# A change to a kernel

A Trainium2 kernel in raw Bass. Each change is traced through the code before it is run; then its result is given, and at the end why.

## The inputs

The reference program's inputs, by name, type and shape:

~~~text
L0_attn_x: float32 [8, 256, 128]
L0_attn_Wq: float32 [128, 128]
L0_attn_bq: float32 [128]
L0_attn_Wkd: float32 [128, 64]
L0_attn_bkd: float32 [64]
L0_attn_Wku: float32 [32, 256]
L0_attn_bku: float32 [256]
L0_attn_Wo: float32 [128, 128]
L0_attn_bo: float32 [128]
L0_ffn_shared_w1: float32 [512, 128]
L0_ffn_shared_b1: float32 [512]
L0_ffn_shared_w2: float32 [128, 512]
L0_ffn_shared_b2: float32 [128]
L0_ffn_router_w: float32 [8, 128]
L0_ffn_router_b: float32 [8]
L0_ffn_spec_w1: float32 [8, 512, 128]
L0_ffn_spec_b1: float32 [8, 512]
L0_ffn_spec_w2: float32 [8, 128, 512]
L0_ffn_spec_b2: float32 [8, 128]
L0_c: float32 [8, 128]
L0_wmod: float32 [128, 768]
L1_attn_alpha: float32 [1, 1, 128]
L1_attn_fc_w: float32 [128, 128]
L1_attn_fc_b: float32 [128]
L1_attn_fc_r_w: float32 [128, 128]
L1_attn_fc_r_b: float32 [128]
L1_attn_fc_i_w: float32 [128, 128]
L1_attn_fc_i_b: float32 [128]
L1_attn_fc_gate_w: float32 [128, 128]
L1_attn_fc_gate_b: float32 [128]
L1_attn_norm_w: float32 [128]
L1_attn_norm2_w: float32 [128]
L1_attn_mlp_gate_w: float32 [384, 128]
L1_attn_mlp_gate_b: float32 [384]
L1_attn_mlp_fc_w: float32 [384, 128]
L1_attn_mlp_fc_b: float32 [384]
L1_attn_out_w: float32 [128, 384]
L1_attn_out_b: float32 [128]
L1_ffn_Wg: float32 [128, 8]
L1_ffn_W1: float32 [8, 128, 256]
L1_ffn_W3: float32 [8, 128, 256]
L1_ffn_W2: float32 [8, 256, 128]
L1_c: float32 [8, 128]
L1_wmod: float32 [128, 768]
~~~

## The kernel

This version passes the check below. Parts that the changes do not touch are left out, as marked.

~~~python
import concourse.bass as bass
from concourse import mybir
from contextlib import ExitStack
TOK, D, BATCHES, SEQ = 2048, 128, 8, 256
BLK, NBLK = 512, 4
HEADS, HD, GROUPS = 16, 8, 4
UNITS = BATCHES * GROUPS
E0, F0 = 9, 512
E1, F1 = 8, 256
SCALE = HD ** -0.5
MASKED = -1e30
VECS = dict(bo=1, bq=4, bk=4, q_sign=1, q_keep=1, k_sign=1, k_keep=1, b1=4 * E0, pb=4, gb=3, fb=3,
            outb=1, alpha=1, norm=1, norm2=1, bkd=1, c=16, prio=8)
MATS = dict(wkd=64, wq=512, wo=512, router=8, wg=8, l1=4 * 128 + 3 * 384)
def columns(widths):
    at, out = 0, {}
    for name, width in widths.items():
        out[name] = at
        at += width
    return out, at
VAT, VN = columns(VECS)
MAT_AT, MN = columns(MATS)
def build(nc, xT, wmod, vecs, mats, kmats, rows, b2, w0, w1, comb0, comb1, outT):
    f32, r32, bf16 = mybir.dt.float32, mybir.dt.float32r, mybir.dt.bfloat16
    ALU, ACT, AX = mybir.AluOpType, mybir.ActivationFunctionType, mybir.AxisListType
    ctx = ExitStack()
    with ctx:
        def sb(name, shape, dt=f32):
            return ctx.enter_context(nc.sbuf_tensor(name, shape, dt))
        def sem(name):
            return ctx.enter_context(nc.semaphore(name))
        def f(ap):
            return ap.bitcast(f32)
        def blk(tile, t, n=BLK):
            return tile[:, t * n:(t + 1) * n]
        X = sb("X", [128, TOK])
        HN = sb("HN", [128, TOK])
        HH = sb("HH", [128, TOK], r32)
        HL = sb("HL", [128, TOK], r32)
        XC = sb("XC", [128, TOK])
        STAT = sb("STAT", [128, TOK])
        AR = sb("AR", [128, 17408])
        RA = sb("RA", [128, 8192], r32)
        WS = sb("WS", [128, 1024])
        WH = sb("WH", [128, 2, 1024], r32)
        WL = sb("WL", [128, 2, 1024], r32)
        V = sb("V", [128, VN])
        M = sb("M", [128, MN])
        LH = sb("LH", [128, MATS["l1"]], r32)
        LL = sb("LL", [128, MATS["l1"]], r32)
        KM = sb("KM", [64, 640])
        ROWS = sb("ROWS", [128, 136])
        B2 = sb("B2", [E0, 128])
        MOD = sb("MOD", [128, 2, 6, 8])
        MC = sb("MC", [128, 2, 2, 8])
        GS = sb("GS", [128, 2, 2, 8])
        GA = sb("GA", [128, 2, 2, 8])
        MG = sb("MG", [128, 2, 2, 8])
        BI = sb("BI", [128, 2, 4])
        SC = sb("SC", [128, 16])
        CON = sb("CON", [128, 4])
        OND = sb("OND", [128, 128])
        IDF = sb("IDF", [128, 128])
        IDB = sb("IDB", [128, 128], bf16)
        MQ = sb("MQ", [128, 256])
        MKK = sb("MKK", [128, 128], bf16)
        SP = sb("SP", [128, 4])
        PS = ctx.enter_context(nc.psum_tensor("PS", [128, 8, 512], f32))
        def vec(name, i=0):
            return V[:, VAT[name] + i:VAT[name] + i + 1]
        def mat(name, i=0, n=128):
            return M[:, MAT_AT[name] + i * n:MAT_AT[name] + (i + 1) * n]
        WMOD = AR[:, 0:1536]
        ON = AR[:, 0:8192].rearrange("p (g n) -> p g n", g=4)
        LAT = AR[0:64, 8192:10240]
        VALL = AR[:, 10240:12288].rearrange("p (i c) -> p i c", i=16)
        PR = AR[:, 12288:15360].rearrange("p (r j n) -> p r j n", r=2, j=4)
        VX = AR[:, 15360:17408].rearrange("p (b k n) -> p b k n", b=2, k=2)
        QKX = RA[:, 0:2048].rearrange("p (g k n) -> p g k n", g=4, k=2)
        QX, KX = QKX[:, :, 0, :], QKX[:, :, 1, :]
        QM = RA[:, 2048:2560].rearrange("p (r n) -> p r n", r=2)
        QKR = RA[:, 2560:3072].rearrange("p (k n) -> p k n", k=2)
        MASKED_S = STAT[:, 0:1024].rearrange("p (q j n) -> p q j n", q=2, j=2)
        QKT = sb("QKT", [128, 2, 256])
        KEPT = sb("KEPT", [128, 2, 4])
        SIGNED = sb("SIGNED", [128, 2, 4])
        NM = sb("NM", [128, 8])
        MP = sb("MP", [128, 2, 128], r32)
        OT = sb("OT", [128, 2, 256])
        SU = sb("SU", [128, 2, 256])
        G = AR[:, 0:2048].rearrange("p (c n) -> p c n", c=4)
        SG = AR[:, 2048:3072].rearrange("p (c n) -> p c n", c=2)
        YW = AR[:, 3072:4096].rearrange("p (r n) -> p r n", r=2)
        ACC = AR[:, 4096:6144]
        WB = AR[:, 6144:10240].rearrange("p (r n) -> p r n", r=2)
        CT = AR[:, 10240:12288]
        GH = RA[:, 0:4096].rearrange("p (r c n) -> p r c n", r=2, c=4)
        GL = RA[:, 4096:8192].rearrange("p (r c n) -> p r c n", r=2, c=4)
        R_, I_, GATE, HS, A_, SA = (AR[:, 2048 * i:2048 * (i + 1)] for i in range(6))
        H2 = AR[:, 12288:14336]
        GG = AR[:, 14336:15872].rearrange("p (c n) -> p c n", c=3)
        PF = AR[:, 15872:17408].rearrange("p (c n) -> p c n", c=3)
        RT = {n: AR[:, 12288 + 128 * i:12416 + 128 * i].rearrange("p (i e) -> p i e", e=8)
              for i, n in enumerate(("lg", "e", "k1", "k2", "e2", "w"))}
        RM = {n: sb("RM_" + n, [128, 16]) for n in ("m", "m1", "km1", "m2", "km2", "den")}
        COMB = sb("COMB", [128, 16, E0])
# ... lines 107 to 131 left out
        def moe_sems(n):
            names = ("logits", "lg", "exps", "rstep", "comb", "combT", "ct", "stored", "b2_psum", "acc_init",
                     "w_in", "split", "wb_in0", "wb_in1", "h", "act", "prod", "gh", "lo", "y", "ymul", "acc")
            return {k: sem(f"moe{n}_{k}") for k in names}
        moe = [moe_sems(0), moe_sems(1)]
        block = ctx.enter_context(nc.Block())
        def values_of(b0, kt, a, b):
            return VX[:, b0 % 2, kt, :].rearrange("p (h c) -> p h c", c=32)[:, :, a:b]
        def centred(k):
            return {0: 0, 1: 1, 2: 2, 5: 3}[k]
        turns = [(2, 0), (2, 1), (3, 0), (2, 2), (3, 1), (2, 3), (3, 2), (3, 3)]
        def norm_at(k, t):
            return 8 + turns.index((k, t)) if k in (2, 3) else 4 * k + t
        projected = [(p, t) for t in range(NBLK) for p in (0, 1, 3)] + [(2, t) for t in range(NBLK)]
        def evacuated(i):
            return sum(p != 3 for p, _ in projected[:i + 1])
        def variance_bank(k, t):
            return 6 + t % 2 if k == 4 else 4 + norm_at(k, t) % 2
        def split_at(k):
            return {1: 0, 3: 1, 4: 2, 5: 3}[k]
        @block.sync
        def _(sp):
# ... lines 154 to 160 left out
            sp.dma_start(B2[:, :], b2).then_inc(in_rows, 16)
            for n, (w, comb, ne, width) in enumerate(((w0, comb0, E0, 1024), (w1, comb1, E1, 768))):
                s = moe[n]
                for e in range(2):
                    if e == 1:
                        sp.wait_ge(s["split"], 2)
                    elif n == 1:
                        sp.wait_ge(moe[0]["split"], 2 * E0)
                    sp.dma_start(WS[:, 0:width], w[e, :, :]).then_inc(s["w_in"], 16)
                sp.wait_ge(s["ct"], 4)
                sp.dma_start(comb, CT[0:ne, :]).then_inc(s["stored"], 16)
                sp.wait_ge(s["stored"], 16)
                for e in range(2):
                    sp.dma_start(WB[:, e, :], comb[e:e + 1, :].to_broadcast([128, TOK])).then_inc(s[f"wb_in{e}"], 16)
                def later(e, slot):
                    sp.wait_ge(s["split"], 2 * e)
                    sp.dma_start(WS[:, 0:width], w[bass.ds(e, 1), :, :].rearrange("a p n -> p (a n)")).then_inc(s["w_in"], 16)
                    sp.wait_ge(s["ymul"], 4 * e - 4)
                    sp.dma_start(WB[:, slot, :], comb[bass.ds(e, 1), :].to_broadcast([128, TOK])).then_inc(s[f"wb_in{slot}"], 16)
                with sp.Fori(0, 3) as it:
                    for u in range(2):
                        later(2 * it + 2 + u, u)
                if ne == 9:
                    later(8, 0)
            for t in range(NBLK):
# ... lines 186 to 188 left out
        @block.gpsimd
        def _(gp):
            gp.memset(CON[:, 0:1], 1e-5).then_inc(const_done, 1)
            gp.memset(CON[:, 1:2], 1e-6).then_inc(const_done, 1)
            gp.memset(CON[:, 2:3], 1.0).then_inc(const_done, 1)
            gp.memset(OND[:, :], 1.0 / D).then_inc(const_done, 1)
            for m in (IDF, IDB, MQ, MKK, MP):
                gp.memset(f(m[:]) if m is MP else m[:], 0.0).then_inc(ident_done, 1)
            gp.wait_ge(ident_done, 5)
            for m in (IDF, IDB):
                gp.affine_select(out=m[:, :], in_=m[:, :], compare_op=ALU.not_equal, fill=1.0, base=0,
                                 pattern=[[-1, 128]], channel_multiplier=1).then_inc(ident_done, 1)
            gp.affine_select(out=MQ[:, 128:256], in_=MQ[:, 128:256], compare_op=ALU.is_ge, fill=MASKED, base=0,
                             pattern=[[-1, 128]], channel_multiplier=1).then_inc(ident_done, 1)
            gp.affine_select(out=MKK[:, :], in_=MKK[:, :], compare_op=ALU.is_ge, fill=MASKED, base=0,
                             pattern=[[1, 128]], channel_multiplier=-1).then_inc(ident_done, 1)
            for b0 in range(2):
                gp.memset(VX[:, b0, :, :], 0.0).then_inc(ones_done, 1)
            gp.wait_ge(ones_done, 2)
            for b0 in range(2):
                for kt in range(2):
                    gp.memset(values_of(b0, kt, 16, 24), 1.0).then_inc(ones_done, 1)
            gp.wait_ge(in_mats, 16)
            lm = M[:, MAT_AT["l1"]:MAT_AT["l1"] + MATS["l1"]]
            gp.tensor_scalar(LH[:, :], lm, 1.0, 0.0, ALU.mult, ALU.add).then_inc(l1_split, 1)
            gp.wait_ge(l1_split, 1)
            gp.tensor_tensor(out=LL[:, :], in0=lm, in1=f(LH[:, :]), op=ALU.subtract).then_inc(l1_split, 1)
            def split_weights(n, e, slot, width):
                s = moe[n]
                gp.tensor_scalar(WH[:, slot, 0:width], WS[:, 0:width], 1.0, 0.0, ALU.mult, ALU.add)\
                  .then_inc(s["split"], 1)
                gp.wait_ge(s["split"], 2 * e + 1)
                gp.tensor_tensor(out=WL[:, slot, 0:width], in0=WS[:, 0:width], in1=f(WH[:, slot, 0:width]),
                                 op=ALU.subtract).then_inc(s["split"], 1)
            def split_hidden(k, src, t):
                if k in (3, 4):
                    gp.wait_ge(nrm_done, norm_at(k, t) + 1)
                else:
                    gp.wait_ge(hn_done, 8 * centred(k) + 2 * t + 2)
                gp.tensor_scalar(blk(HH, t), blk(src, t), 1.0, 0.0, ALU.mult, ALU.add).then_inc(hh_done, 1)
            def experts(n, ne, width):
                s = moe[n]
                def acc(m, t, e=None):
                    gp.wait_ge(s["ymul"], m + 1)
                    if e is not None:
                        gp.wait_ge(s["w_in"], 16 * (e + 1))
                        gp.wait_ge(s["y"], m + 3)
                    if not isinstance(m, int) or m > 0:
                        gp.wait_ge(s["acc"], m)
                    gp.tensor_tensor(out=blk(ACC, t), in0=blk(ACC, t), in1=YW[:, t % 2, :], op=ALU.add)\
                      .then_inc(s["acc"], 1)
                gp.wait_ge(s["acc_init"], 4)
                for m in range(8):
                    acc(m, m % 4, 2 + m // 4 if m % 4 == 1 else None)
                    if m % 4 == 1:
                        split_weights(n, 2 + m // 4, m // 4, width)
                with gp.Fori(1, 3) as it:
                    for u in range(8):
                        acc(8 * it + u, u % 4, 2 * it + 2 + u // 4 if u % 4 == 1 else None)
                        if u % 4 == 1:
                            split_weights(n, 2 * it + 2 + u // 4, u // 4, width)
                for m in range(24, 4 * ne):
                    acc(m, m % 4, 8 if m == 25 and ne == 9 else None)
                    if m == 25 and ne == 9:
                        split_weights(n, 8, 0, width)
            def join(n):
                gp.wait_ge(qk_evac, 4 * n + 4)
                if n >= 4:
                    gp.wait_ge(st_done, 2 * n - 6)
                gp.tensor_tensor(out=QKX[:, n % 4, :, :], in0=QKT[:, :, :], in1=f(QKR), op=ALU.add)\
                  .then_inc(qx_ready, 2)
            for n in range(3):
                join(n)
            for n in range(UNITS):
                if n + 3 < UNITS:
                    join(n + 3)
            gp.wait_ge(moe[0]["w_in"], 16)
            split_weights(0, 0, 0, 1024)
            for t in range(NBLK):
                split_hidden(1, HN, t)
            for c in range(4):
                gp.wait_ge(moe[0]["act"], 2 * (c + 1))
                gp.tensor_tensor(out=GL[:, 0, c, :], in0=G[:, c, :], in1=f(GH[:, 0, c, :]), op=ALU.subtract)\
                  .then_inc(moe[0]["lo"], 1)
            gp.wait_ge(moe[0]["w_in"], 32)
            split_weights(0, 1, 1, 1024)
            experts(0, E0, 1024)
            gp.wait_ge(moe[0]["y"], 4 * E0)
            for e in range(2):
                gp.wait_ge(moe[1]["w_in"], 16 * (e + 1))
                split_weights(1, e, e, 768)
            for t in range(NBLK):
                split_hidden(3, XC, t)
            for t in range(NBLK):
                split_hidden(4, XC, t)
            for t in range(NBLK):
                for c in range(3):
                    i = 3 * t + c
                    gp.wait_ge(pf_done, i + 1)
                    if t >= 2:
                        gp.wait_ge(z_psum, t - 1)
                    gp.tensor_scalar(GH[:, t % 2, c, :], PF[:, c, :], 1.0, 0.0, ALU.mult, ALU.add)\
                      .then_inc(ph_done, 1)
            for t in range(NBLK):
                split_hidden(5, HN, t)
            gp.wait_ge(x_upd, 12)
            gp.memset(ACC, 0.0).then_inc(moe[1]["acc_init"], 4)
            experts(1, E1, 768)
        @block.scalar
        def _(act):
            def square(k, src, t):
                if k in (0, 1, 2, 5):
                    act.wait_ge(cen_done, 4 * centred(k) + t + 1)
                elif k == 3:
                    act.wait_ge(hn_done, 16 + 2 * t + 2)
                else:
                    act.wait_ge(hs2_done, t + 1)
                if k > 0:
                    act.wait_ge(nrm_done, norm_at(k - 1, t) + 1)
                act.activation(blk(STAT, t), blk(src, t), ACT.Square).then_inc(sq_done, 1)
            def inverse(k, t):
                eps = CON[:, 1:2] if k in (3, 4) else CON[:, 0:1]
                at = norm_at(k, t)
                act.wait_ge(var_done, at + 1)
                act.activation(blk(STAT, t), PS[:, variance_bank(k, t), :], ACT.Ln, bias=eps).then_inc(lnv_done, 1)
                act.wait_ge(lnv_done, at + 1)
                act.activation(blk(STAT, t), blk(STAT, t), ACT.Exp, scale=-0.5).then_inc(rstd_done, 1)
            def norm_stats(k, src):
                act.preload_act_table_set("natural_log_exp_and_others")
                for t in range(NBLK):
                    square(k, src, t)
                    if t > 0:
                        inverse(k, t - 1)
                inverse(k, NBLK - 1)
            def router_exp(n):
                s = moe[n]
                act.wait_ge(s["lg"], 3)
                act.activation(RT["e"][:, :, :], RT["lg"][:, :, :], ACT.Exp).then_inc(s["exps"], 1)
# ... lines 327 to 339 left out
            def evac_proj(n, g):
                if isinstance(n, int) and n == 0:
                    act.wait_ge(qk_bias, 4)
                act.wait_ge(proj_done, n + 1)
                if not (isinstance(n, int) and n == 0):
                    act.wait_ge(qx_ready, 2 * n)
                for i, name in enumerate(("q", "k")):
                    act.activation(QKT[:, i, :], PS[:, 6, 256 * i:256 * i + 256], ACT.Identity,
                                   bias=KEPT[:, i, g:g + 1], scale=vec(name + "_keep")).then_inc(qk_evac, 1)
                    act.activation(QKR[:, i, :], PS[:, 6, 256 * i:256 * i + 256], ACT.Identity,
                                   bias=SIGNED[:, i, g:g + 1], scale=vec(name + "_sign")).then_inc(qk_evac, 1)
            def exps(n, n0):
                for h in range(2):
                    act.wait_ge(st_done, 2 * n + h + 1)
                    if n0 >= 2:
                        act.wait_ge(pv_done, n - 1)
                    act.activation(PR[:, n0 % 2, 2 * h:2 * h + 2, :], PS[:, 2 + 2 * h:4 + 2 * h, 0:384],
                                   ACT.Exp, scale=SCALE).then_inc(exp_done, 1)
            def evac_out(n, n0):
                act.wait_ge(pv_done, n + 1)
                if n0 >= 2:
                    act.wait_ge(on_done, n - 1)
                act.activation(OT[:, n0 % 2, :], PS[:, 7, 0:256], ACT.Copy).then_inc(ot_done, 1)
            def recip(n, n0):
                act.wait_ge(su_done, n + 1)
                act.activation(SU[:, n0 % 2, :], SU[:, n0 % 2, :], ACT.Ln).then_inc(ls_done, 1)
                act.wait_ge(ls_done, n + 1)
                act.activation(SU[:, n0 % 2, :], SU[:, n0 % 2, :], ACT.Exp, scale=-1.0).then_inc(rsx_done, 1)
            def step(n0, it=0):
                n = n0 + 8 * it
                if n0 >= 2:
                    evac_out(n - 2, n0 - 2)
                exps(n, n0)
                if n0 + 3 < UNITS:
                    evac_proj(n + 3, (n0 + 3) % 4)
                if n0 >= 2:
                    recip(n - 2, n0 - 2)
# ... lines 377 to 380 left out
            for n in range(4):
                step(n)
            with act.Fori(0, 3) as it:
                for u in range(8):
                    step(4 + u, it)
# ... lines 386 to 401 left out
            def gelus(m, m0, e):
                for c in range(4):
# ... lines 404 to 406 left out
                    if m0 >= 2:
                        act.wait_ge(s["y"], m - 1)
                    if m0 % 4 == 0 and c == 0:
                        act.wait_ge(bias_done, e + 1)
                    bias = BI[:, m0 // 4 % 2, c:c + 1]
                    act.activation(G[:, c, :], PS[:, c, :], ACT.Gelu_apprx_tanh, bias=bias).then_inc(s["act"], 1)
                    act.activation(GH[:, m0 % 2, c, :], PS[:, c, :], ACT.Gelu_apprx_tanh, bias=bias)\
                       .then_inc(s["act"], 1)
                    if m0 % 4 == 3 and c == 0 and m0 < 35:
                        act.activation(BI[:, (m0 // 4 + 1) % 2, :], V[:, bass.ds(VAT["b1"] + 4 * e + 4, 4)],
                                       ACT.Copy).then_inc(bias_done, 1)
            act.activation(BI[:, 0, :], V[:, VAT["b1"]:VAT["b1"] + 4], ACT.Copy).then_inc(bias_done, 1)
            for m in range(8):
                gelus(m, m, m // 4)
            with act.Fori(1, 4) as it:
                for u in range(8):
                    gelus(8 * it + u, 8 + u, 2 * it + u // 4)
# ... lines 424 to 453 left out
            def root(t):
                act.wait_ge(sa_done, 2 * t + 2)
                act.activation(blk(SA, t), blk(SA, t), ACT.Ln).then_inc(ln_done, 1)
                act.wait_ge(ln_done, t + 1)
                act.activation(blk(SA, t), blk(SA, t), ACT.Exp, scale=0.5).then_inc(sqrt_done, 1)
# ... lines 459 to 486 left out
            router_exp(1)
            s1 = moe[1]
            def silus(m, m0):
                for c in range(2):
                    act.wait_ge(s1["h"], 2 * m + c + 1)
                    if m0 >= 1:
                        act.wait_ge(s1["prod"], 2 * m - 2 + c + 1)
                    act.activation(SG[:, c, :], PS[:, c, :], ACT.Silu).then_inc(s1["act"], 1)
                    act.wait_ge(s1["prod"], 2 * m + c + 1)
                    if m0 >= 2:
                        act.wait_ge(s1["y"], m - 1)
                    act.activation(GH[:, m0 % 2, c, :], G[:, c, :], ACT.Copy).then_inc(s1["gh"], 1)
            for m in range(8):
                silus(m, m)
            with act.Fori(1, 4) as it:
                for u in range(8):
                    silus(8 * it + u, 8 + u)
        @block.vector
        def _(dve):
            def centre(k, t):
                dve.wait_ge(mean_done, 4 * centred(k) + t + 1)
                dve.tensor_tensor(out=blk(XC, t), in0=blk(X, t), in1=PS[:, t, :], op=ALU.subtract)\
                   .then_inc(cen_done, 1)
            def normalise(k, t):
                layer, which = k // 2 if k < 5 else 1, {0: 0, 1: 1, 2: 0, 5: 1}[k]
                dve.wait_ge(rstd_done, norm_at(k, t) + 1)
                dve.tensor_tensor(out=blk(HN, t), in0=blk(XC, t), in1=blk(STAT, t), op=ALU.mult)\
                   .then_inc(nrm_done, 1)
                dve.wait_ge(nrm_done, norm_at(k, t) + 1)
                for b in (2 * t, 2 * t + 1):
                    dve.tensor_scalar(blk(HN, b, SEQ), blk(HN, b, SEQ), MC[:, layer, which, b:b + 1],
                                      MOD[:, layer, 3 * which, b:b + 1], ALU.mult, ALU.add)\
                       .then_inc(hn_done, 1)
            def rms(k, src, weight, t):
                dve.wait_ge(rstd_done, norm_at(k, t) + 1)
                dve.scalar_tensor_tensor(out=blk(XC, t), in0=blk(src, t), scalar=vec(weight),
                                         in1=blk(STAT, t), op0=ALU.mult, op1=ALU.mult)\
                   .then_inc(nrm_done, 1)
            def rest(k, src, t):
                dve.wait_ge(hh_done, 4 * split_at(k) + t + 1)
                dve.tensor_tensor(out=blk(HL, t), in0=blk(src, t), in1=f(blk(HH, t)), op=ALU.subtract)\
                   .then_inc(hl_done, 1)
            def residual_acc(n, s, ne, t):
                dve.wait_ge(s["acc"], 4 * ne - 3 + t)
                for b in (2 * t, 2 * t + 1):
                    ins = dve.scalar_tensor_tensor(out=blk(X, b, SEQ), in0=blk(ACC, b, SEQ),
                                                   scalar=MG[:, n, 1, b:b + 1], in1=blk(X, b, SEQ),
                                                   op0=ALU.mult, op1=ALU.add)
                ins.then_inc(x_upd, 1)
            def route(n, ne):
                s = moe[n]
                count = [0]
# ... lines 539 to 541 left out
                def each(x):
                    return x.unsqueeze(2).to_broadcast([128, 16, 8])
                def link(ins, name="rstep"):
                    count[0] += name == "rstep"
                    ins.then_inc(s[name], 1)
                    if name == "rstep":
                        dve.wait_ge(s[name], count[0])
                dve.wait_ge(s["logits"], 1)
                lp = PS[:, 7, 0:128].rearrange("p (i e) -> p i e", e=8)
                if n == 0:
                    rb = ROWS[:, 128:136].unsqueeze(1).to_broadcast([128, 16, 8])
                    dve.wait_ge(in_rows, 32)
                    dve.tensor_tensor(out=lg, in0=lp, in1=rb, op=ALU.add).then_inc(s["lg"], 1)
                else:
                    dve.tensor_copy(lg, lp).then_inc(s["lg"], 1)
                dve.wait_ge(s["lg"], 1)
                dve.tensor_reduce(m, lg, axis=AX.X, op=ALU.max).then_inc(s["lg"], 1)
                dve.wait_ge(s["lg"], 2)
                dve.tensor_tensor(out=lg, in0=lg, in1=each(m), op=ALU.subtract).then_inc(s["lg"], 1)
                dve.wait_ge(s["exps"], 1)
                link(dve.tensor_reduce(m1, e, axis=AX.X, op=ALU.max))
                link(dve.tensor_tensor(out=k1, in0=e, in1=each(m1), op=ALU.is_equal))
                link(dve.tensor_tensor(out=k1, in0=k1, in1=prio, op=ALU.mult))
                link(dve.tensor_reduce(km1, k1, axis=AX.X, op=ALU.max))
                link(dve.tensor_tensor(out=k1, in0=k1, in1=each(km1), op=ALU.is_equal))
                link(dve.scalar_tensor_tensor(out=e2, in0=k1, scalar=-2.0, in1=e, op0=ALU.mult, op1=ALU.add))
                link(dve.tensor_reduce(m2, e2, axis=AX.X, op=ALU.max))
                link(dve.tensor_tensor(out=k2, in0=e2, in1=each(m2), op=ALU.is_equal))
                link(dve.tensor_tensor(out=k2, in0=k2, in1=prio, op=ALU.mult))
                link(dve.tensor_reduce(km2, k2, axis=AX.X, op=ALU.max))
                link(dve.tensor_tensor(out=k2, in0=k2, in1=each(km2), op=ALU.is_equal))
                link(dve.tensor_tensor(out=k1, in0=k1, in1=k2, op=ALU.add))
                link(dve.tensor_tensor(out=w, in0=k1, in1=e, op=ALU.mult))
                link(dve.tensor_tensor(out=den, in0=m1, in1=m2, op=ALU.add))
                link(dve.reciprocal(den, den))
                dve.tensor_tensor(out=COMB[:, :, 0:8], in0=w, in1=each(den), op=ALU.mult).then_inc(s["comb"], 1)
                if ne == 9:
                    dve.memset(COMB[:, :, 8:9], 1.0).then_inc(s["comb"], 1)
            def routes_in(n, ne):
                s = moe[n]
                for t in range(NBLK):
                    dve.wait_ge(s["combT"], t + 1)
                    dve.tensor_copy(CT[0:ne, t * BLK:(t + 1) * BLK], PS[0:ne, 6 + t % 2, :]).then_inc(s["ct"], 1)
            def moe_scale(s, m, m0, pair):
                slot = m0 // 4 % 2
                dve.wait_ge(s["y"], m + 1)
                dve.wait_ge(s[f"wb_in{slot}"], 16 * (pair + 1))
                if m0 >= 2:
                    dve.wait_ge(s["acc"], m - 1)
                t = m0 % 4
                dve.tensor_tensor(out=YW[:, m0 % 2, :], in0=PS[:, 4 + m0 % 4, :],
                                  in1=WB[:, slot, t * BLK:(t + 1) * BLK], op=ALU.mult).then_inc(s["ymul"], 1)
            dve.wait_ge(in_vec, 16)
            for t in range(NBLK):
                centre(0, t)
            dve.wait_ge(mod_psum, 1)
            mp = PS[:, 7, 0:96].rearrange("p (l i b) -> p l i b", l=2, i=6)
            dve.tensor_copy(MOD[:, :, :, :], mp).then_inc(mod_done, 1)
            dve.tensor_scalar(MC[:, :, :, :], mp[:, :, 1::3, :], 1.0, None, ALU.add).then_inc(mod_done, 1)
            dve.wait_ge(mod_done, 2)
            gates = MOD[:, :, 2::3, :]
            dve.tensor_scalar(GS[:, :, :, :], gates, 0.0, 2.0, ALU.is_ge, ALU.mult).then_inc(gate_done, 1)
            for layer in range(2):
                dve.scalar_tensor_tensor(out=GA[:, layer, :, :], in0=gates[:, layer, :, :], scalar=-1.0,
                                         in1=gates[:, layer, :, :], op0=ALU.mult, op1=ALU.max)\
                   .then_inc(gate_done, 1)
            dve.wait_ge(gate_done, 3)
            dve.tensor_scalar(GA[:, :, :, :], GA[:, :, :, :], 0.25, None, ALU.max).then_inc(gate_done, 1)
            dve.wait_ge(gate_done, 4)
            dve.scalar_tensor_tensor(out=MG[:, :, :, :].rearrange("p l w b -> p (l w b)"),
                                     in0=GS[:, :, :, :].rearrange("p l w b -> p (l w b)"), scalar=-1.0,
                                     in1=GA[:, :, :, :].rearrange("p l w b -> p (l w b)"),
                                     op0=ALU.add, op1=ALU.mult).then_inc(gate_done, 1)
            for t in range(NBLK):
                normalise(0, t)
            def all_values(j):
                dve.wait_ge(v_psum, j + 1)
                dve.tensor_tensor(out=VALL[:, 4 * j:4 * j + 4, :],
                                  in0=PS[:, 2 + j, :].rearrange("p (i c) -> p i c", i=4),
                                  in1=ROWS[:, 0:128].unsqueeze(1).to_broadcast([128, 4, 128]), op=ALU.add)\
                   .then_inc(vall_done, 1)
            nmv = NM[:, :].rearrange("p (q j) -> p q j", q=2)
            def maxima(n, n0, h):
                dve.wait_ge(s_done, 2 * n + h + 1)
                if h == 0 and n0 >= 1:
                    dve.wait_ge(mp_ready, 2 * n)
                for q, (first, width) in enumerate(((0, 128), (128, 256))):
                    for j in range(2):
                        mm = dve.tensor_tensor_reduce(
                            out=MASKED_S[:, q, j, 0:width], in0=PS[:, j, first:first + width], in1=MQ[:, 256 - width:256],
                            scale=-1.0, scalar=-MASKED, op0=ALU.add, op1=ALU.min,
                            accum_out=NM[:, 4 * q + 2 * h + j:4 * q + 2 * h + j + 1])
                    mm.then_inc(max_done, 1)
            def spread_max(n, n0):
                dve.wait_ge(max_done, 4 * n + 4)
                if n0 >= 1:
                    dve.wait_ge(mt_done, n)
                dve.tensor_copy(MP[:, :, 24::32], nmv).then_inc(mp_ready, 1)
                dve.wait_ge(mp_ready, 2 * n + 1)
                dve.tensor_tensor(out=f(MP[:, :, 25::32]), in0=nmv, in1=f(MP[:, :, 24::32]),
                                  op=ALU.subtract).then_inc(mp_ready, 1)
            def with_max(n, n0):
                dve.wait_ge(mt_done, n + 1)
                if n0 >= 2:
                    dve.wait_ge(st_done, 2 * n - 2)
                dve.tensor_tensor(out=QM[:, n0 % 2, :], in0=f(QX[:, n0 % 4, :]), in1=PS[:, 7, 256:512], op=ALU.add)\
                   .then_inc(qm_ready, 1)
            def spread_sum(n, n0):
                if n0 == 0:
                    dve.wait_ge(ot_done, n + 1)
                dve.stream_shuffle(SU[:, n0 % 2, :], OT[:, n0 % 2, :], [16] * 32).then_inc(su_done, 1)
            def divide(n, n0, it):
                dve.wait_ge(rsx_done, n + 1)
                if n0 + 1 < UNITS:
                    dve.wait_ge(ot_done, n + 2)
                if n0 >= 1:
                    dve.wait_ge(on_done, n)
                dve.tensor_tensor(out=ON[:, n0 % 4, bass.ds((2 * it + n0 // 4) * SEQ, SEQ)],
                                  in0=OT[:, n0 % 2, :], in1=SU[:, n0 % 2, :], op=ALU.mult).then_inc(on_done, 1)
            def place_values(b, b0):
                for kt in range(2):
                    own = VALL[:, bass.ds(2 * b + kt, 1), :].rearrange("p a (h c) -> p (a h) c", c=8)
                    dve.tensor_copy(values_of(b0, kt, 0, 8), own).then_inc(vx_ready, 1)
            def attended(t):
                dve.wait_ge(wo_done, t + 1)
                for b in (2 * t, 2 * t + 1):
                    dve.tensor_scalar(blk(XC, b, SEQ), PS[:, 6, (b % 2) * SEQ:(b % 2 + 1) * SEQ], vec("bo"),
                                      MG[:, 0, 0, b:b + 1], ALU.add, ALU.mult).then_inc(y_scaled, 1)
                dve.wait_ge(y_scaled, 2 * t + 2)
                dve.tensor_tensor(out=blk(X, t), in0=blk(X, t), in1=blk(XC, t), op=ALU.add).then_inc(x_upd, 1)
            def step(n0, it=0):
                n = n0 + 8 * it
# ... lines 674 to 678 left out
                if n0 >= 2:
                    spread_sum(n - 2, n0 - 2)
                if n0 % 4 == 0 and n0 > 0:
                    place_values(2 * it + n0 // 4, n0 // 4)
                if n0 + 1 < UNITS:
# ... lines 684 to 688 left out
            for i, name in enumerate(("q", "k")):
                bias = V[:, VAT["b" + name]:VAT["b" + name] + 4]
                dve.tensor_scalar(KEPT[:, i, :], bias, vec(name + "_keep"), None, ALU.mult).then_inc(qk_bias, 1)
                dve.tensor_scalar(SIGNED[:, i, :], bias, vec(name + "_sign"), None, ALU.mult).then_inc(qk_bias, 1)
            dve.wait_ge(sp_done, 3)
            dve.scalar_tensor_tensor(out=SP[:, 3:4], in0=vec("alpha"), scalar=0.0, in1=SP[:, 2:3],
                                     op0=ALU.max, op1=ALU.add).then_inc(sp_done, 1)
            dve.wait_ge(sp_done, 4)
            dve.tensor_scalar(SP[:, 3:4], SP[:, 3:4], -8.0, None, ALU.mult).then_inc(sp_done, 1)
            dve.wait_ge(ident_done, 9)
            dve.wait_ge(in_rows, 32)
# ... lines 700 to 736 left out
            def bias_sum(t):
                dve.wait_ge(s["b2_psum"], t + 1)
                dve.tensor_copy(blk(ACC, t), PS[:, 6 + t % 2, :]).then_inc(s["acc_init"], 1)
            def lower0(m, m0):
                for c in range(4):
                    dve.wait_ge(s["act"], 2 * (4 * m + c + 1))
                    if m0 >= 2:
                        dve.wait_ge(s["y"], m - 1)
                    dve.tensor_tensor(out=GL[:, m0 % 2, c, :], in0=G[:, c, :], in1=f(GH[:, m0 % 2, c, :]),
                                      op=ALU.subtract).then_inc(s["lo"], 1)
# ... lines 747 to 751 left out
            for m in range(2, 8):
                lower0(m + 1, m + 1)
                moe_scale(s, m - 2, m - 2, 0)
            with dve.Fori(1, 4) as it:
                for u in range(8):
                    lower0(8 * it + u + 1, 9 + u)
# ... lines 758 to 787 left out
            for t in range(NBLK):
# ... lines 789 to 791 left out
                dve.scalar_tensor_tensor(out=blk(HS, t), in0=PS[:, i % 8, :], scalar=vec("pb", 3),
                                         in1=blk(I_, t), op0=ALU.add, op1=ALU.mult).then_inc(hsi_done, 1)
            def one_less_square(t):
                dve.wait_ge(a_done, t + 1)
                dve.scalar_tensor_tensor(out=blk(SA, t), in0=blk(A_, t), scalar=-1.0, in1=blk(A_, t),
                                         op0=ALU.mult, op1=ALU.mult).then_inc(sa_done, 1)
                dve.wait_ge(sa_done, 2 * t + 1)
                dve.tensor_scalar(blk(SA, t), blk(SA, t), 1.0, 1e-37, ALU.add, ALU.max).then_inc(sa_done, 1)
            def recurrence(t):
                dve.wait_ge(hsi_done, t + 1)
# ... lines 802 to 804 left out
                for b in (2 * t, 2 * t + 1):
                    dve.tensor_tensor_scan(out=blk(I_, b, SEQ), data0=blk(A_, b, SEQ), data1=blk(HS, b, SEQ),
                                           initial=0.0, op0=ALU.mult, op1=ALU.add).then_inc(scan_done, 1)
                dve.wait_ge(scan_done, 2 * t + 2)
                dve.wait_ge(p1_done, 8 + t + 1)
                dve.tensor_tensor(out=blk(H2, t), in0=blk(I_, t), in1=blk(GATE, t), op=ALU.mult).then_inc(hs2_mul, 1)
                dve.wait_ge(hs2_mul, t + 1)
                dve.tensor_tensor(out=blk(H2, t), in0=blk(H2, t), in1=blk(HN, t), op=ALU.add).then_inc(hs2_done, 1)
            one_less_square(0)
            one_less_square(1)
# ... lines 815 to 828 left out
            def mlp_mid(t):
                for c in range(3):
# ... lines 831 to 834 left out
                    dve.scalar_tensor_tensor(out=PF[:, c, :], in0=PS[:, 3 + c, :], scalar=vec("fb", c),
                                             in1=GG[:, c, :], op0=ALU.add, op1=ALU.mult).then_inc(pf_done, 1)
                for c in range(3):
                    i = 3 * t + c
# ... lines 839 to 841 left out
            def mlp_out(t):
                dve.wait_ge(z_psum, t + 1)
                dve.scalar_tensor_tensor(out=blk(XC, t), in0=PS[:, 6 + t % 2, :], scalar=vec("outb"),
                                         in1=blk(H2, t), op0=ALU.add, op1=ALU.add).then_inc(z_done, 1)
                dve.wait_ge(z_done, t + 1)
                for b in (2 * t, 2 * t + 1):
                    ins = dve.scalar_tensor_tensor(out=blk(X, b, SEQ), in0=blk(XC, b, SEQ),
                                                   scalar=MG[:, 1, 0, b:b + 1], in1=blk(X, b, SEQ),
                                                   op0=ALU.mult, op1=ALU.add)
                ins.then_inc(x_upd, 1)
            mlp_mid(0)
            for t in range(3):
                mlp_mid(t + 1)
                mlp_out(t)
            centre(5, 0)
            centre(5, 1)
            mlp_out(3)
            centre(5, 2)
            normalise(5, 0)
            centre(5, 3)
            normalise(5, 1)
            rest(5, HN, 0)
            normalise(5, 2)
            rest(5, HN, 1)
            normalise(5, 3)
            rest(5, HN, 2)
            rest(5, HN, 3)
            route(1, E1)
            routes_in(1, E1)
            s1 = moe[1]
            def middle1(m, m0, meanwhile=None):
                for c in range(2):
                    dve.wait_ge(s1["act"], 2 * m + c + 1)
                    if m0 >= 1:
                        dve.wait_ge(s1["lo"], 2 * m - 2 + c + 1)
                    dve.tensor_tensor(out=G[:, c, :], in0=PS[:, 2 + c, :], in1=SG[:, c, :], op=ALU.mult)\
                       .then_inc(s1["prod"], 1)
                    if c == 1 and meanwhile:
                        meanwhile()
                    dve.wait_ge(s1["gh"], 2 * m + c + 1)
                    if m0 >= 2:
                        dve.wait_ge(s1["y"], m - 1)
                    dve.tensor_tensor(out=GL[:, m0 % 2, c, :], in0=G[:, c, :], in1=f(GH[:, m0 % 2, c, :]),
                                      op=ALU.subtract).then_inc(s1["lo"], 1)
            for m in range(3):
                middle1(m, m)
            for m in range(2, 8):
                middle1(m + 1, m + 1, lambda: moe_scale(s1, m - 2, m - 2, 0))
            with dve.Fori(1, 3) as it:
                for u in range(8):
                    middle1(8 * it + u + 1, 9 + u,
                            lambda: moe_scale(s1, 8 * it + u - 2, 6 + u, it - (u < 2)))
            for m in range(24, 31):
                middle1(m + 1, m + 1, lambda: moe_scale(s1, m - 2, m - 2, (m - 2) // 8))
            for m in (29, 30, 31):
                moe_scale(s1, m, m, 3)
            for t in range(NBLK):
                residual_acc(1, s1, E1, t)
        @block.tensor
        def _(pe):
            def three(out, wh, wl, xh, xl, first, last):
                pe.matmul(out, wh, xh, start=first, stop=False)
                pe.matmul(out, wl, xh, start=False, stop=False)
                return pe.matmul(out, wh, xl, start=False, stop=last)
            def mean(k, t):
                if k == 0:
                    pe.wait_ge(in_x[t], 16)
                else:
                    pe.wait_ge(x_upd, 4 * centred(k) + t - 3)
                if k == 1 and t == 0:
                    pe.wait_ge(max_done, 4 * UNITS)
                elif k == 1 and t == 2:
                    pe.wait_ge(exp_done, 2 * UNITS - 1)
                pe.matmul(PS[:, t, :], OND[:, :], blk(X, t), start=True, stop=True).then_inc(mean_done, 1)
            def variance(k, t):
                at = norm_at(k, t)
                pe.wait_ge(sq_done, at + 1)
                if k == 1 and t == 0:
                    pe.wait_ge(exp_done, 2 * UNITS)
                if at >= 2:
                    pe.wait_ge(lnv_done, at - 1)
                pe.matmul(PS[:, variance_bank(k, t), :], OND[:, :], blk(STAT, t), start=True, stop=True)\
                  .then_inc(var_done, 1)
            def router(n, t):
                name = ("router", "wg")[n]
                pe.wait_ge(hn_done, 8 * centred((1, 5)[n]) + 2 * t + 2)
                for i in range(4 * t, 4 * t + 4):
                    mm = pe.matmul(PS[:, 7, 8 * i:8 * i + 8], HN[:, 128 * i:128 * i + 128], mat(name, 0, 8),
                                   start=True, stop=True)
                if t == 3:
                    mm.then_inc(moe[n]["logits"], 1)
            def route_out(n, ne, t):
                s = moe[n]
                if t == 0:
                    pe.wait_ge(s["comb"], 2 if ne == 9 else 1)
                if t >= 2:
                    pe.wait_ge(s["ct"], t - 1)
                for i in range(4 * t, 4 * t + 4):
                    mm = pe.transpose(PS[0:ne, 6 + t % 2, 128 * (i % 4):128 * (i % 4) + 128], COMB[:, i, 0:ne],
                                      IDF[:, :])
                mm.then_inc(s["combT"], 1)
# ... lines 943 to 964 left out
            def project(n, n0, it):
                g, cols = n0 % 4, bass.ds((2 * it + n0 // 4) * SEQ, SEQ)
                if n0 >= 1:
                    pe.wait_ge(qk_evac, 4 * n)
                pe.matmul(PS[:, 6, 0:256], mat("wq", g), HN[:, cols], start=True, stop=True)
                pe.matmul(PS[:, 6, 256:512], KM[:, 128 * g:128 * g + 128], LAT[:, cols], start=True, stop=True)\
                  .then_inc(proj_done, 1)
            def diagonal(bank):
                return PS[:, bank, :].rearrange("p (a b) -> p a b", b=256)[:, :, 0:128]
            def mask(m):
                return m[:, :].unsqueeze(1).to_broadcast([128, 2, 128])
            def scores(n, n0, h):
                g = n0 % 4
                if h == 0:
                    pe.wait_ge(qx_ready, 2 * n + 2)
                    if n0 >= 1:
                        pe.wait_ge(max_done, 4 * n)
                else:
                    pe.wait_ge(max_done, 4 * n + 2)
                for j in range(2):
# ... lines 985 to 1018 left out
            def out_proj(t):
                pe.wait_ge(on_done, 8 * t + 8)
                if t == 0:
                    pe.wait_ge(qk_evac, 4 * UNITS)
                else:
                    pe.wait_ge(y_scaled, 2 * t)
                for g in range(4):
                    mm = pe.matmul(PS[:, 6, :], mat("wo", g), ON[:, g, t * BLK:(t + 1) * BLK],
                                   start=(g == 0), stop=(g == 3))
                mm.then_inc(wo_done, 1)
            def maxima_t(n, n0):
                pe.wait_ge(mp_ready, 2 * n + 2)
                if n0 >= 3:
                    pe.wait_ge(ot_done, n - 2)
                for q in range(2):
                    mm = pe.transpose(PS[:, 7, 256 + 128 * q:384 + 128 * q], f(MP[:, q, :]), IDF[:, :])
                mm.then_inc(mt_done, 1)
            def step(n0, it=0):
# ... lines 1037 to 1041 left out
                if n0 + 3 < UNITS:
                    project(n + 3, n0 + 3, it)
                else:
                    out_proj(n0 - 29)
                if n0 + 1 < UNITS:
# ... lines 1047 to 1051 left out
            def keep_clock(count, bank=7):
                for _ in range(count):
                    pe.matmul(PS[:, bank, :], LH[:, 0:128], LH[:, 0:512], start=True, stop=True)
# ... lines 1055 to 1079 left out
            for n in range(1, 4):
                step(n)
            with pe.Fori(0, 3) as it:
                for u in range(8):
                    step(4 + u, it)
# ... lines 1085 to 1102 left out
            def bias_out(t):
                pe.wait_ge(s["ct"], 4)
                if t >= 2:
                    pe.wait_ge(s["acc_init"], t - 1)
                pe.matmul(PS[:, 6 + t % 2, :], B2[:, :], CT[0:E0, t * BLK:(t + 1) * BLK], start=True, stop=True)\
                  .then_inc(s["b2_psum"], 1)
            def hidden0(m, m0, c):
                slot, t = m0 // 4 % 2, m0 % 4
                w = slice(128 * c, 128 * c + 128)
                if m0 >= 1:
                    pe.wait_ge(s["act"], 2 * (4 * m - 3 + c))
                three(PS[:, c, :], WH[:, slot, w], WL[:, slot, w], blk(HH, t), blk(HL, t), True, True)\
                    .then_inc(s["h"], 1)
            def output0(m, m0, c):
                slot = m0 // 4 % 2
                w = slice(512 + 128 * c, 640 + 128 * c)
                pe.wait_ge(s["lo"], 4 * m + c + 1)
                if c == 0 and m0 >= 4:
                    pe.wait_ge(s["ymul"], m - 3)
                elif c == 0 and m0 >= 2:
                    pe.wait_ge(s["acc_init"], 1 + m0)
                mm = three(PS[:, 4 + m0 % 4, :], WH[:, slot, w], WL[:, slot, w], GH[:, m0 % 2, c, :],
                           GL[:, m0 % 2, c, :], c == 0, c == 3)
                if c == 3:
                    mm.then_inc(s["y"], 1)
            def step0(m, m0, e_next, ahead=True, between=None):
                if ahead and m0 % 4 == 3:
                    pe.wait_ge(s["split"], 2 * e_next + 2)
                for c in range(4):
                    if ahead:
                        hidden0(m + 1, m0 + 1, c)
                    output0(m, m0, c)
                    if between:
                        between(c)
            def routes_between(c):
                if c == 1 or c == 2:
                    route_out(0, E0, 2 * c - 2)
                    route_out(0, E0, 2 * c - 1)
            def biases_between(c):
                bias_out(c)
# ... lines 1143 to 1148 left out
            for m in range(2, 8):
                step0(m, m, m // 4 + 1)
            with pe.Fori(1, 4) as it:
                for u in range(8):
                    step0(8 * it + u, 8 + u, 2 * it + u // 4 + 1)
            for m in range(32, 35):
                step0(m, m, 8)
            def between_last(c):
                if c == 1:
                    mean(2, 0)
                elif c == 2:
                    mean(2, 1)
# ... lines 1161 to 1166 left out
            def projections(first, end):
                for i in range(first, end):
                    p, t = projected[i]
                    w = slice(128 * p, 128 * p + 128)
                    pe.wait_ge(hl_done, 4 + t + 1)
                    if i >= 8:
                        pe.wait_ge(p1_done, evacuated(i - 8))
                        if projected[i - 8][0] == 3:
                            pe.wait_ge(hsi_done, projected[i - 8][1] + 1)
                    three(PS[:, i % 8, :], LH[:, w], LL[:, w], blk(HH, t), blk(HL, t), True, True)\
                        .then_inc(p1_psum, 1)
# ... lines 1178 to 1189 left out
            def mlp_hidden(t):
                for c in range(3):
                    i = 3 * t + c
                    pe.wait_ge(hl_done, 8 + t + 1)
                    if t >= 1:
                        pe.wait_ge(pf_done, i - 2)
                    for which in range(2):
                        w = slice(512 + 384 * which + 128 * c, 640 + 384 * which + 128 * c)
                        mm = three(PS[:, 3 * which + c, :], LH[:, w], LL[:, w], blk(HH, t), blk(HL, t), True, True)
                    mm.then_inc(mlp_psum, 1)
                    if t == 0 and c == 0:
                        variance(4, 3)
            def mlp_output(t):
                if t >= 2:
                    pe.wait_ge(z_done, t - 1)
                else:
                    pe.wait_ge(lnv_done, 20)
                for c in range(3):
                    pe.wait_ge(pl_done, 3 * t + c + 1)
                    w = slice(1280 + 128 * c, 1408 + 128 * c)
                    mm = three(PS[:, 6 + t % 2, :], LH[:, w], LL[:, w], GH[:, t % 2, c, :], GL[:, t % 2, c, :],
                               c == 0, c == 2)
                mm.then_inc(z_psum, 1)
# ... lines 1213 to 1229 left out
            router(1, 3)
            s1 = moe[1]
            def hidden1(m, m0, c):
                slot, t = m0 // 4 % 2, m0 % 4
                if m0 >= 1:
                    pe.wait_ge(s1["act"], 2 * m - 1 + c)
                    pe.wait_ge(s1["prod"], 2 * m - 1 + c)
                for which in range(2):
                    w = slice(256 * which + 128 * c, 256 * which + 128 * c + 128)
                    mm = three(PS[:, 2 * which + c, :], WH[:, slot, w], WL[:, slot, w], blk(HH, t), blk(HL, t),
                               True, True)
                mm.then_inc(s1["h"], 1)
            def output1(m, m0, c):
                slot = m0 // 4 % 2
                w = slice(512 + 128 * c, 640 + 128 * c)
                pe.wait_ge(s1["lo"], 2 * m + c + 1)
                if c == 0 and m0 >= 4:
                    pe.wait_ge(s1["ymul"], m - 3)
                elif c == 0 and m0 >= 2:
                    pe.wait_ge(s1["ct"], 1 + m0)
                mm = three(PS[:, 4 + m0 % 4, :], WH[:, slot, w], WL[:, slot, w], GH[:, m0 % 2, c, :],
                           GL[:, m0 % 2, c, :], c == 0, c == 1)
                if c == 1:
                    mm.then_inc(s1["y"], 1)
            def step1(m, m0, e_next, ahead=True):
                if ahead and m0 % 4 == 3:
                    pe.wait_ge(s1["split"], 2 * e_next + 2)
                for c in range(2):
                    if ahead:
                        hidden1(m + 1, m0 + 1, c)
                    output1(m, m0, c)
            pe.wait_ge(hl_done, 16)
            pe.wait_ge(s1["split"], 2)
            for c in range(2):
                hidden1(0, 0, c)
            for t in range(NBLK):
                route_out(1, E1, t)
            for m in range(8):
                step1(m, m, m // 4 + 1)
            with pe.Fori(1, 3) as it:
                for u in range(8):
                    step1(8 * it + u, 8 + u, 2 * it + u // 4 + 1)
            for m in range(24, 32):
                step1(m, m, m // 4 + 1, ahead=m < 31)
def layouts(inputs):
# ... lines 1275 to 1277 left out
    def heads(v, parts):
        v = v.reshape(v.shape[:-1] + (4, 4, 1, 8))
        out = np.zeros(v.shape[:-2] + (4, 8), f4)
        out[..., :parts, :] = v
        return out.reshape(out.shape[:-4] + (4, 128))
    vecs = np.zeros((128, VN), f4)
    def put(name, v):
        v = v.reshape(v.shape[0], -1)
        vecs[:v.shape[0], VAT[name]:VAT[name] + v.shape[1]] = v
# ... lines 1287 to 1308 left out
    put("prio", np.tile(np.arange(8, 0, -1, dtype=f4), (128, 1)))
# ... lines 1310 to 1324 left out
    return dict(
# ... lines 1326 to 1330 left out
        rows=np.tile(rows, (128, 1)),
# ... lines 1332 to 1335 left out
def kernel(**inputs):
# ... lines 1337 to 1341 left out
    for name, value in layouts(inputs).items():
        value = np.ascontiguousarray(value)
        arrays[f"in_{name}"] = value
        args.append(nc.dram_tensor(f"in_{name}", value.shape, mybir.dt.from_np(value.dtype),
                                   kind="ExternalInput").ap())
    for n, ne in enumerate((E0, E1)):
        args.append(nc.dram_tensor(f"comb_{n}", (ne, TOK), mybir.dt.float32, kind="Internal").ap())
    args.append(nc.dram_tensor("out_xT", (D, TOK), mybir.dt.float32, kind="ExternalOutput").ap())
# ... lines 1350 to 1353 left out
~~~

## The check

Each version is built for the chip and then run in the instruction-level simulator with its race detector on. The run must end, and the outputs must be finite and agree with the reference within bounds. A version can fail by a data race, a semaphore race, a deadlock, NaN or inf, wrong values, a read of memory that it has not written, or a refusal by the build. The simulator fills memory that was never written with NaN and refuses most reads of bytes that still belong to an earlier tile.

## Change 1, to the kernel above

~~~diff
--- before.py
+++ after.py
@@ -228,29 +228,12 @@
                 gp.tensor_scalar(blk(HH, t), blk(src, t), 1.0, 0.0, ALU.mult, ALU.add).then_inc(hh_done, 1)
             def experts(n, ne, width):
                 s = moe[n]
-                def acc(m, t, e=None):
-                    gp.wait_ge(s["ymul"], m + 1)
-                    if e is not None:
-                        gp.wait_ge(s["w_in"], 16 * (e + 1))
-                        gp.wait_ge(s["y"], m + 3)
-                    if not isinstance(m, int) or m > 0:
-                        gp.wait_ge(s["acc"], m)
-                    gp.tensor_tensor(out=blk(ACC, t), in0=blk(ACC, t), in1=YW[:, t % 2, :], op=ALU.add)\
-                      .then_inc(s["acc"], 1)
-                gp.wait_ge(s["acc_init"], 4)
-                for m in range(8):
-                    acc(m, m % 4, 2 + m // 4 if m % 4 == 1 else None)
-                    if m % 4 == 1:
-                        split_weights(n, 2 + m // 4, m // 4, width)
-                with gp.Fori(1, 3) as it:
-                    for u in range(8):
-                        acc(8 * it + u, u % 4, 2 * it + 2 + u // 4 if u % 4 == 1 else None)
-                        if u % 4 == 1:
-                            split_weights(n, 2 * it + 2 + u // 4, u // 4, width)
-                for m in range(24, 4 * ne):
-                    acc(m, m % 4, 8 if m == 25 and ne == 9 else None)
-                    if m == 25 and ne == 9:
-                        split_weights(n, 8, 0, width)
+                def split_after(m, e, slot):
+                    gp.wait_ge(s["w_in"], 16 * (e + 1))
+                    gp.wait_ge(s["y"], m + 3)
+                    split_weights(n, e, slot, width)
+                for e in range(2, ne):
+                    split_after(4 * e - 7, e, e % 2)
             def join(n):
                 gp.wait_ge(qk_evac, 4 * n + 4)
                 if n >= 4:
@@ -591,6 +574,9 @@
                 t = m0 % 4
                 dve.tensor_tensor(out=YW[:, m0 % 2, :], in0=PS[:, 4 + m0 % 4, :],
                                   in1=WB[:, slot, t * BLK:(t + 1) * BLK], op=ALU.mult).then_inc(s["ymul"], 1)
+                dve.wait_ge(s["ymul"], m + 1)
+                dve.tensor_tensor(out=blk(ACC, t), in0=blk(ACC, t), in1=YW[:, m0 % 2, :], op=ALU.add)\
+                   .then_inc(s["acc"], 1)
             dve.wait_ge(in_vec, 16)
             for t in range(NBLK):
                 centre(0, t)
~~~

### Trace

1. The diff, in order.
 - Hunk 1 (gpsimd, `experts`): the `acc` helper goes, with its waits on `ymul`, `y`, `w_in` and `acc`, its add into `ACC` and its `acc` increment. The line `gp.wait_ge(s["acc_init"], 4)` goes too. The loops become `split_after(4 * e - 7, e, e % 2)` for e from 2 to ne-1, touching `WS`, `WH`, `WL`, `w_in`, `y`, `split`.
 - Hunk 2 (vector, `moe_scale`): adds `dve.wait_ge(s["ymul"], m + 1)` and a DVE add of `YW[:, m0 % 2, :]` into `blk(ACC, t)`, incrementing `acc`. Both layers use it.

2. Do the splits still wait for enough? `split_weights` writes `WH` and `WL` slot e%2, last used by expert e-2. For e=2 the argument is m=1, so the wait is `y` >= 4: outputs 0 to 3, all of expert 0. For e=5, m=13 and `y` >= 16, so experts 0 to 3 are done. For e=8, m=25 and `y` >= 28, so expert 6 is done. Hidden matmuls of the same trip are issued ahead of the outputs, and the Trainium skill's TensorE page states that MATMULs start and complete in program order. `w_in` >= 16*(e+1) covers `WS`: 48, 96, 144. The old code gave the same three numbers at m=1, 13 and 25. The internal `wait_ge(s["split"], 2 * e + 1)` still counts, since two increments come per expert from e=0. These splits close.

3. Can the earlier start of the splits, no longer held by `ymul` and `acc`, block anything? PE at m0=3 waits `split` >= 2*1+2 = 4, met by experts 0 and 1. At m=7 it waits for 6, from e=2, which needs only `y` >= 4 and the third weight load. That load waits `split` >= 4. No cycle appears.

4. Is the new add ordered after the multiply that feeds it? The multiply ends with `.then_inc(s["ymul"], 1)` and the add waits for `ymul` >= m+1. For m=0 that is 1, for m=12 it is 13, for the last m of layer 0 it is 36. Only DVE increments `ymul`, once per m. The wait matters because DVE's drain alone does not make a read after a write safe, and it is present. Closed.

5. Is `YW` reused safely? Multiply m writes slot m%2, which add m-2 read. `moe_scale` waits `acc` >= m-1 for m0 >= 2; with adds 0 to m-2 giving m-1 increments, that covers add m-2. At m=2 the value is 1, at m=17 it is 16. In the dynamic loops m0 starts at 6 or more in layer 1, and the same wait is emitted. Closed.

6. Are successive adds into one `ACC` block ordered, now that `gp.wait_ge(s["acc"], m)` is gone? Block t is touched at m and m+4. Before add m+4, `moe_scale(m+4)` has waited `acc` >= m+3, so adds 0 to m+2 have completed, add m among them. Adds in between touch other blocks. Closed by `dve.wait_ge(s["acc"], m - 1)`.

7. Does `residual_acc` still see its totals? It waits `acc` >= 4*ne-3+t: 33 to 36 for ne=9, 29 to 32 for ne=8. One increment per m still gives 36 and 32. Closed.

8. Operands: `ACC` and `YW` are both f32 SBUF at partition 0, 512 columns each, legal for `tensor_tensor` on DVE, with both inputs in one quadrant. In-place output has the same pattern as in0. No space grows.

9. Who initialises `ACC` in layer 0, without the removed wait? DVE's `bias_sum` writes `blk(ACC, t)` and increments `acc_init`. The first `moe_scale(s, 0, 0, 0)` comes after `lower0(3, 3)`, which waits `act` up to 32. Gelu 3 needs hidden matmul 3, whose c=1 to 3 parts PE issues after `output0(2, 2, 0)`, and that waits `acc_init` >= 1+2 = 3. So blocks 0 to 2 are initialised before add 0. Add 3 uses block 3: `moe_scale` waits `y` >= 4, and `output0(3, 3, 0)` waited `acc_init` >= 4. Layer 0 is ordered through PE, though the direct wait is gone.

10. Who initialises `ACC` in layer 1? Not DVE: gpsimd runs `gp.memset(ACC, 0.0).then_inc(moe[1]["acc_init"], 4)` after `split_hidden(5, HN, t)` and `gp.wait_ge(x_upd, 12)`. The only printed waiter on `moe[1]["acc_init"]` was the removed line in `experts`. Can another path order the memset before DVE's add 0? The waits ahead of that add, one by one:
 - `y` >= 1 comes from `output1(0, 0, 1)`. PE there waits `lo` and, only for m0 2 and 3, `s1["ct"]`, not `acc_init` as in `output0`.
 - Layer 1's first `split` waits are 2 and, at m0=3, 4. Both are met by `split_weights(1, e, e, 768)` for e=0, 1, issued before `split_hidden(3, ...)` and so before the memset.
 - `hl_done` >= 16 reaches back to `hh_done` 16, incremented by the instruction before the memset. That proves nothing about the memset itself.
 - `wb_in0` >= 16 comes from the sync queue after `stored` and `ct`, which DVE increments in `routes_in`.
 - `act`, `gh`, `prod` and `lo` come from ScalarE's printed `silus` and DVE's `middle1`; neither waits for gpsimd.

11. When does any path first include something later than the memset? The next gpsimd increments are expert 2's splits, `split` 5 and 6. PE waits for 6 at m=7, before `hidden1(8, ...)`. `middle1(8, 8, ...)` then depends on it, and its `meanwhile` is `moe_scale(s1, 5, 5, 0)`. So adds 0 to 4, over blocks 0, 1, 2, 3 and 0 again, precede anything that could follow the memset.

12. Could a left-out line close it? `route` lacks three lines, and some ScalarE lines and PE lines before `router(1, 3)` are left out; these are not visible. DVE's own layer 1 stretch from `mlp_out` onwards is otherwise printed, and no printed line there waits on `acc_init`. The Trainium skill's architecture overview says that engines are independent processors synchronised only by semaphores, so issuing the memset early proves no order.

13. Weighing: the splits, `YW`, repeated adds, residual counts and layer 0 initialisation all hold. Layer 1's memset on gpsimd and DVE's read-modify-write of the same `ACC` columns have nothing between them on the printed lines. In time the memset probably finishes well before add 0, so values may come out right, but the detector looks at ordering. The forecast is a data race on `ACC`, between the layer 1 memset and the first DVE adds.

Verdict before the run: it fails with a data race (chance of passing: 6 in 100).

### Result

The version failed with a data race.

~~~text
RaceCondition: Single-core race (core 0)
READ(AR) without proper synchronization with prior op WRITE(AR) which is Pool instruction #113, but this READ is only synchronized with Pool instructions through #112.
Prior Instruction I-440 :  PL Memset out=[dt.float32@AR_set+4096:[[17408, 128], [1, 2048]]] mode=Const constant=0  update:S[moe1_acc_init]+=4
Current Instruction I-3807 : DVE TensorTensor wait:S[moe1_ymul]>=1 out=[dt.float32@AR_set+4096:[[17408, 128], [1, 512]]] in=[dt.float32@AR_set+4096:[[17408, 128], [1, 512]], dt.float32@AR_set+3072:[[17408, 128], [1, 512]]] op=AluOpType.add  update:S[moe1_acc]++1
~~~

## Trying a fix

Step 10: Pool #113 (I-440) is the layer 1 memset of `ACC` (`AR` 4096); DVE's I-3807 is add 0, waiting only for `moe1_ymul` >= 1. DVE needs the removed `acc_init` >= 4 wait before its first layer 1 add; step 9's layer 0 order holds.

~~~diff
--- before.py
+++ after.py
@@ -872,4 +872,5 @@
             for m in range(3):
                 middle1(m, m)
+            dve.wait_ge(s1["acc_init"], 4)
             for m in range(2, 8):
                 middle1(m + 1, m + 1, lambda: moe_scale(s1, m - 2, m - 2, 0))
~~~

The memset raises `moe[1]["acc_init"]` by 4, so the wait orders it before every layer 1 add. No cycle follows: the memset needs `x_upd` >= 12 and `hn_done`, which DVE's earlier work supplies. Later adds are chained by `acc`, and layer 0 already ran past its own adds. The remaining risk is a later race in the layer 1 loops that the first message hid; the printed waits give no sign of one. Chance of passing: 93 in 100.

The patched version passed the check.

The run confirms that `dve.wait_ge(s1["acc_init"], 4)` cures the race and exposes no second fault in the check; the patched version was not run on a chip. The whole change is kept. The wait also holds `middle1(3, 3)` and multiply 0, which do not touch `ACC`, so it gives up their possible overlap with the memset. No other printed place needs mending: the check passes layer 0 without a guard of its own.

## Why change 1 failed

The rule: an access must be ordered after another engine's write through a semaphore. The Trainium skill's architecture overview states that engines synchronise only through semaphores and that unsynced access to the same memory is a real hazard. Before the change the adds ran on gpsimd, the engine of the memset, behind `gp.wait_ge(s["acc_init"], 4)`.

On a chip a late memset could erase partial sums; the long DVE work before add 0 makes that unlikely (not run).

The trace in hindsight. The forecast was right. Step 10 decided it: it followed the main waits ahead of add 0 (not those inside `route`, such as `exps`, nor `combT`) and found that `hl_done` >= 16 reaches back only to "the instruction before the memset", which fits the last Pool instruction that the message counts as synchronised. Step 11 recounts correctly when the order would first bind. Step 9 leans on the wait of `gelus`, which is left out, and step 12 leaves hidden lines open; the message closes the latter. The patched version adds no layer 0 guard, so in the simulator step 9's conclusion and the slot and split counts of steps 2 to 7 stand. Step 13's guess that the memset finishes early remains not run.

To carry over. When work on a buffer moves to another engine, list every wait that the deleted block held and ask, layer by layer, which engine writes the buffer first. A layer initialised by the new engine itself may already be ordered by waits that remain, though the engine's queue alone does not make its read after its own write safe. One initialised elsewhere needs that wait on the new engine, unless another chain of semaphore waits already orders the write before the first access.
